# A change to a kernel

A Trainium2 kernel in Tile for eight cores. Each change is traced through the code before it is run; then its result is given, and at the end why.

## The reference

~~~python
import numpy as np
import jax
import jax.numpy as jnp
def _softmax(x, axis=-1):
    return jax.nn.softmax(x, axis=axis)
def _gelu(x):
    return jax.nn.gelu(x, approximate=True)
def _silu(x):
    return jax.nn.silu(x)
def _sigmoid(x):
    return jax.nn.sigmoid(x)
def _layernorm(x, axis=-1, eps=1e-05):
    m = jnp.mean(x, axis=axis, keepdims=True)
    v = jnp.var(x, axis=axis, keepdims=True)
    return (x - m) / jnp.sqrt(v + eps)
def _scatter_add(tgt, idx, src, axis=0):
    return tgt.at[idx].add(src)
def _segment_sum(src, seg, n):
    return jax.ops.segment_sum(src, seg, n)
kernel_name = 'mk_rec_standalone_d1_rec_r8_5ce131'
def setup_float32(seed: int=0):
    np.random.seed(seed)
    _w = jnp.asarray
    def _rec_inputs():
        import jax
        import jax.numpy as jnp
        _rk = jax.random.key(0)
        r_inputs = -0.00171016 + 1.00035 * jax.random.normal(jax.random.fold_in(_rk, 1), (512, 40, 32), jnp.float32)
        return r_inputs
    r_inputs = _rec_inputs()
    def _L0_rec_setup():
        import jax, jax.numpy as jnp
        import numpy as np
        B, F0, K = (256, 40, 32)
        CIN_SIZE = [200, 200]
        def _cin(inputs, params):
            Bb, F0_, Kk = inputs.shape
            res = inputs
            outs = []
            for wq, wk, wv, cw in params:
                x0_wk = inputs * wk
                x0_wv = inputs * wv
                xi_wq = res * wq
                phi = jnp.einsum('bfk,bgk->bkfg', x0_wk, xi_wq)
                alpha = jax.nn.softmax(phi, axis=2)
                x = alpha * jnp.transpose(x0_wv, (0, 2, 1))[:, :, :, None]
                x = x.reshape(Bb, Kk, -1)
                out = jnp.einsum('bkc,cj->bjk', x, cw[0])
                outs.append(out)
                res = out
            cat = jnp.concatenate(outs, axis=1)
            return cat.sum(axis=-1)
        key = jax.random.key(0)
        ks = jax.random.split(key, 1 + 4 * len(CIN_SIZE))
        field_num = [F0] + CIN_SIZE
        d = {'inputs': jax.random.normal(ks[0], (B, F0, K), dtype=jnp.float32)}
        for i in range(len(CIN_SIZE)):
            d[f'wq{i}'] = jax.random.normal(ks[1 + 4 * i], (1, field_num[i], K), dtype=jnp.float32) * 0.05
            d[f'wk{i}'] = jax.random.normal(ks[2 + 4 * i], (1, F0, K), dtype=jnp.float32) * 0.05
            d[f'wv{i}'] = jax.random.normal(ks[3 + 4 * i], (1, F0, K), dtype=jnp.float32) * 0.05
            lim = (6.0 / (F0 * field_num[i] + field_num[i + 1])) ** 0.5
            d[f'cw{i}'] = jax.random.uniform(ks[4 + 4 * i], (1, F0 * field_num[i], field_num[i + 1]), minval=-lim, maxval=lim, dtype=jnp.float32)
        return d
    _L0_rec_all = _L0_rec_setup()
    _L0_rec_in = {k: v for k, v in _L0_rec_all.items() if k in ('wq0', 'wk0', 'wv0', 'cw0', 'wq1', 'wk1', 'wv1', 'cw1')}
    del _L0_rec_all
    return {'r_inputs': r_inputs, 'L0_rec_wq0': _L0_rec_in['wq0'], 'L0_rec_wk0': _L0_rec_in['wk0'], 'L0_rec_wv0': _L0_rec_in['wv0'], 'L0_rec_cw0': _L0_rec_in['cw0'], 'L0_rec_wq1': _L0_rec_in['wq1'], 'L0_rec_wk1': _L0_rec_in['wk1'], 'L0_rec_wv1': _L0_rec_in['wv1'], 'L0_rec_cw1': _L0_rec_in['cw1']}
def reference_float32(r_inputs, L0_rec_wq0, L0_rec_wk0, L0_rec_wv0, L0_rec_cw0, L0_rec_wq1, L0_rec_wk1, L0_rec_wv1, L0_rec_cw1):
    import jax
    import jax.numpy as jnp
    def _L0_rec_ref(inputs, wq0, wk0, wv0, cw0, wq1, wk1, wv1, cw1):
        import jax, jax.numpy as jnp
        import numpy as np
        B, F0, K = (256, 40, 32)
        CIN_SIZE = [200, 200]
        def _cin(inputs, params):
            Bb, F0_, Kk = inputs.shape
            res = inputs
            outs = []
            for wq, wk, wv, cw in params:
                x0_wk = inputs * wk
                x0_wv = inputs * wv
                xi_wq = res * wq
                phi = jnp.einsum('bfk,bgk->bkfg', x0_wk, xi_wq)
                alpha = jax.nn.softmax(phi, axis=2)
                x = alpha * jnp.transpose(x0_wv, (0, 2, 1))[:, :, :, None]
                x = x.reshape(Bb, Kk, -1)
                out = jnp.einsum('bkc,cj->bjk', x, cw[0])
                outs.append(out)
                res = out
            cat = jnp.concatenate(outs, axis=1)
            return cat.sum(axis=-1)
        return _cin(inputs, [(wq0, wk0, wv0, cw0), (wq1, wk1, wv1, cw1)])
    y = _L0_rec_ref(r_inputs, L0_rec_wq0, L0_rec_wk0, L0_rec_wv0, L0_rec_cw0, L0_rec_wq1, L0_rec_wk1, L0_rec_wv1, L0_rec_cw1)
    return y
_drawn_inputs = setup_float32
def setup_float32(seed=0):
    import zlib
    import numpy as np
    out = dict(_drawn_inputs(seed))
    spreads = {}
    factors = {'L0_rec_wq0': 8.0, 'L0_rec_wk0': 8.0, 'L0_rec_wq1': 64.0, 'L0_rec_wk1': 64.0}
    for name, (base, spread) in spreads.items():
        noise = np.random.default_rng([zlib.crc32(name.encode()), seed]).standard_normal(out[name].shape)
        drawn = base * np.exp(spread * noise) if base else spread * noise
        out[name] = jnp.asarray(drawn.astype(out[name].dtype))
    for name, factor in factors.items():
        out[name] = (out[name] * factor).astype(out[name].dtype)
    return out
def setup_inputs():
    return {k: jnp.asarray(v).astype(jnp.bfloat16) for k, v in setup_float32(0).items()}
def reference(**inputs):
    out = reference_float32(**{k: v.astype(jnp.float32) for k, v in inputs.items()})
    return jax.tree.map(lambda v: v.astype(jnp.bfloat16), out)
~~~

## The kernel

This version passes the check below.

~~~python
import numpy as np
import concourse.bass as bass
import concourse.tile as tile
from concourse import mybir
BF = mybir.dt.bfloat16
F32 = mybir.dt.float32
AF = mybir.ActivationFunctionType
OP = mybir.AluOpType
AX = mybir.AxisListType
def input_shard_spec():
    return {"r_inputs": (("core_a", "core_b", "hbm"), None, None)}
def _consts():
    p = np.arange(128)
    kk = np.arange(16)
    c32 = np.arange(32)
    c16 = np.arange(16)
    cols = {}
    cols["I"] = np.eye(128)
    cols["mkk"] = np.repeat((p[:, None] % 16 == kk[None, :]), 10, axis=1)
    cols["mk16"] = (p[:, None] % 16 == kk[None, :])
    cols["m8"] = (np.arange(40)[None, :] % 8 == p[:, None] // 16)
    cols["SA"] = (p[:, None] % 32 == p[None, :] % 32)
    cols["SB"] = (p[:, None] % 8 == p[None, :] % 8)
    cols["SC"] = (p[:, None] % 8 == p[None, :] % 8) & (p[:, None] < 96)
    for u in range(2):
        cols[f"dK{u}"] = (c32[None, :] == u * 16 + p[:, None] % 16)
    for b2 in range(2):
        cols[f"sb{b2}"] = (c16[None, :] == (p[:, None] % 8) * 2 + b2)
    cols["Z"] = np.zeros((128, 32))
    names, arrs, off = {}, [], 0
    for n, a in cols.items():
        names[n] = (off, a.shape[1])
        arrs.append(a.astype(np.float32))
        off += a.shape[1]
    tb = np.concatenate(arrs, axis=1)
    f = {}
    f["mfj"] = (p[:, None] // 32 == np.arange(4)[None, :])
    f["sgn"] = np.where((p[:, None] // 16) % 2 == 1, -1.0, 1.0)
    f["sC"] = (p[:, None] % 32 == c16[None, :])
    fn, fa, off = {}, [], 0
    for n, a in f.items():
        fn[n] = (off, a.shape[1])
        fa.append(a.astype(np.float32))
        off += a.shape[1]
    return names, tb, fn, np.concatenate(fa, axis=1)
def kernel(tc, ins, outs):
    nc = tc.nc
    import contextlib
    import ml_dtypes
    V, S, T, G = nc.vector, nc.scalar, nc.tensor, nc.gpsimd
    Q = nc.sync
    x = ins["r_inputs"]
    out = outs[0]
    cn, ctab, fn, ftab = _consts()
    ctab_d = nc.inline_tensor(ctab.astype(ml_dtypes.bfloat16), name="ctab")
    ftab_d = nc.inline_tensor(ftab, name="ftab")
    def v(t, off, *dims, p0=0, pn=None):
        base = t[:]
        ps, pc = base.ap[0]
        pn = pc - p0 if pn is None else pn
        return bass.AP(base.tensor, base.offset + p0 * ps + off, [[ps, pn]] + [list(q) for q in dims])
    def d(t, off, *dims):
        base = t[:]
        return bass.AP(base.tensor, base.offset + off, [list(q) for q in dims])
    with contextlib.ExitStack() as es:
        P = lambda name, bufs, **kw: es.enter_context(tc.tile_pool(name=name, bufs=bufs, **kw))
        cp = P("cp", 1)
        hp = P("hp", 2)
        qp = P("qp", 2)
        ep = P("ep", 1)
        dp = P("dp", 1, space=bass.MemoryType.DRAM)
        big = P("big", 3, space=bass.MemoryType.PSUM)
        pa = P("pa", 1, space=bass.MemoryType.PSUM)
        pb = P("pb", 1, space=bass.MemoryType.PSUM)
        par = {"n": 0, "both": True}
        def bank():
            par["n"] += 1
            if par["both"] and par["n"] % 2:
                return pa.tile([128, 512], F32, name="pa")
            return pb.tile([128, 512], F32, name="pb")
        S.preload_act_table_set("natural_log_exp_and_others")
        ct = cp.tile([128, ctab.shape[1]], BF, name="ct")
        ft = cp.tile([128, ftab.shape[1]], F32, name="ft")
        xn = cp.tile([80, 32, 32], BF, name="xn")
        wn = cp.tile([80, 5, 32], BF, name="wn")
        wqn = cp.tile([100, 2, 32], BF, name="wqn")
        def C(n, p0=0, pn=128):
            o, w = cn[n]
            return ct[p0:p0 + pn, o:o + w]
        def CB(n, *dims):
            a = C(n)
            return bass.AP(a.tensor, a.offset, [list(a.ap[0])] + [list(q) for q in dims])
        def F(n, j=0, w=1):
            o, _ = fn[n]
            return ft[:, o + j:o + j + w]
        Q.dma_start(out=xn[:, 0:8, :], in_=d(x, 0, [32, 80], [2560, 8], [1, 32]))
        S.dma_start(out=ct[:], in_=ctab_d[:])
        Q.dma_start(out=wn[0:40, 0, :], in_=ins["L0_rec_wk0"][0, :, :])
        S.dma_start(out=ft[:], in_=ftab_d[:])
        Q.dma_start(out=wn[0:40, 1, :], in_=ins["L0_rec_wq0"][0, :, :])
        S.dma_start(out=wn[0:40, 3, :], in_=ins["L0_rec_wk1"][0, :, :])
        for b2 in range(2):
            Q.dma_start(out=wn[b2 * 40:b2 * 40 + 40, 2, :], in_=ins["L0_rec_wv0"][0, :, :])
        S.dma_start(out=wn[0:40, 4, :], in_=ins["L0_rec_wv1"][0, :, :])
        Q.dma_start(out=xn[:, 8:32, :], in_=d(x, 16 * 1280, [32, 80], [2560, 24], [1, 32]))
        S.dma_start(out=wqn[:], in_=d(ins["L0_rec_wq1"], 0, [32, 100], [3200, 2], [1, 32]))
        cw0a = cp.tile([128, 10, 200], BF, name="cw0a")
        cw0b = cp.tile([128, 3, 200], BF, name="cw0b")
        cw1a = cp.tile([128, 50, 200], BF, name="cw1a")
        cw1b = cp.tile([80, 20, 200], BF, name="cw1b")
        vsel = [cp.tile([128, 8, 192], BF, name=f"vsel{i}") for i in range(2)]
        dB = cp.tile([128, 32 * 160], BF, name="dB")
        qba = cp.tile([128, 32, 4, 32], BF, name="qba")
        qbb = cp.tile([128, 32, 4, 8], BF, name="qbb")
        mine = cp.tile([128, 400], BF, name="mine")
        G.memset(cw0b[96:128, :, :], 0.0)
        C0 = (0, 3, 6, 7)
        cw0 = ins["L0_rec_cw0"]
        cw1 = ins["L0_rec_cw1"]
        for fj in range(4):
            G.dma_start(out=v(cw0a, 0, [200, 10], [1, 200], p0=32 * fj, pn=32),
                        in_=d(cw0, fj * 80000, [200, 32], [8000, 10], [1, 200]))
        Bd = dp.tile([8, 40, 200], BF, name="Bd")
        G.dma_start(out=d(Bd, 0, [200, 40], [8000, 8], [1, 200]), in_=d(cw0, 6400, [8000, 40], [200, 8], [1, 200]))
        for c in range(4):
            o, n = (0, 600) if c < 3 else (400, 200)
            G.dma_start(out=v(cw0b, o, [1, n], p0=32 * c, pn=32),
                        in_=d(Bd, C0[c] * 200 + o, [2000, 4], [8000, 8], [1, n]))
        for t in vsel:
            G.memset(t[:], 0.0)
        G.memset(mine[:], 0.0)
        Vd = dp.tile([4, 4, 40, 128], BF, name="Vd")
        Wd = dp.tile([4, 4, 4, 4, 384], BF, name="Wd")
        Qd = [dp.tile([8, 128, 200], BF, name=f"Qd{h}") for h in range(4)]
        Rd = [dp.tile([128, 200], BF, name=f"Rd{q}") for q in range(16)]
        Xd = [dp.tile([16, 64, 200], BF, name=f"Xd{h}") for h in range(4)]
        wt = {}
        def weights0():
            wd = hp.tile([40, 4, 2, 8, 16], BF, name="wd", tag="xd", bufs=1)
            V.tensor_copy(v(wd, 0, [128, 4], [16, 8], [1, 16]), v(wn, 0, [16, 4], [0, 8], [1, 16], pn=40))
            V.tensor_copy(v(wd, 512, [128, 4], [16, 8], [1, 16]), v(wn, 96, [16, 4], [0, 8], [1, 16], pn=40))
            wis = bank()
            for wi, w in enumerate((0, 2)):
                for i in range(4):
                    kh, b2 = divmod(i, 2)
                    T.matmul(wis[32 * i:32 * i + 32, wi * 40:wi * 40 + 40], lhsT=v(wd, (w * 2 + kh) * 128, [1, 32]),
                             rhs=C("I", 0, 40)[:, 0:40], start=True, stop=True, skip_group_check=True)
            wks = cp.tile([128, 2, 40], F32, name="wks")
            V.tensor_scalar(wks[:], v(wis, 0, [40, 2], [1, 40]), F("sgn"), None, OP.mult)
            wps = bank()
            for w in (1, 3):
                for kh in range(2):
                    T.matmul(wps[:, (w * 2 + kh) * 40:(w * 2 + kh) * 40 + 40], lhsT=v(wd, (w * 2 + kh) * 128, [1, 128]),
                             rhs=C("I", 0, 40)[:, 0:40], start=True, stop=True)
            wq0s = cp.tile([128, 2, 2, 40], BF, name="wq0s")
            V.tensor_scalar(wq0s[:], v(wps, 80, [40, 2], [0, 2], [1, 40]), F("sgn"), None, OP.mult)
            wv1m = cp.tile([128, 2, 2, 2, 40], BF, name="wv1m")
            for g in range(2):
                V.tensor_tensor(wv1m[:, g], v(wps, 240, [40, 2], [0, 2], [1, 40]), CB("m8", [0, 2], [0, 2], [1, 40]), OP.mult)
            wt.update(wks=wks, wq0s=wq0s, wv1m=wv1m)
        def weights1():
            wqd = hp.tile([100, 2, 2, 16, 8], BF, name="wqd", tag="xd", bufs=1)
            V.tensor_copy(v(wqd, 0, [128, 4], [8, 16], [1, 8]), v(wqn, 0, [16, 4], [1, 16], [0, 8]))
            wqp = bank()
            for gh in range(2):
                for kh in range(2):
                    T.matmul(wqp[:, kh * 200 + gh * 100:kh * 200 + gh * 100 + 100], lhsT=v(wqd, (gh * 2 + kh) * 128, [1, 128]),
                             rhs=C("I", 0, 100)[:, 0:100], start=True, stop=True)
            wq1r = cp.tile([128, 400], BF, name="wq1r")
            V.tensor_copy(wq1r[:], wqp[:, 0:400])
            wt["wq1r"] = wq1r
        st = {}
        def vload(h0, n):
            for h in range(h0, h0 + n):
                vn = hp.tile([80, 2, 16, 8], BF, name="vn")
                V.tensor_tensor(v(vn, 0, [128, 2], [1, 8], [8, 16]), v(xn, h * 256, [16, 2], [32, 8], [1, 16]),
                                v(wn, 64, [16, 2], [0, 8], [1, 16]), OP.mult)
                Q.dma_start(out=d(Vd, h * 20480, [128, 80], [10240, 2], [1, 128]), in_=vn[:])
            for c in range(4):
                Q.dma_start(out=d(Wd, c * 24576 + h0 * 1536, [384, n * 4], [6144, 4], [1, 384]),
                            in_=d(Vd, h0 * 20480 + C0[c] * 128, [5120, n * 4], [1280, 4], [1, 384]))
        def vread(h):
            vxa = hp.tile([128, 4, 10, 128], BF, name="vxa", bufs=1)
            for i in range(4):
                Q.dma_start(out=v(vxa, i * 1280, [1, 1280]), in_=d(Vd, h * 20480 + i * 5120, [1280, 4], [0, 32], [1, 1280]))
            vxb = hp.tile([128, 4, 384], BF, name="vxb", bufs=1)
            Q.dma_start(out=v(vxb, 0, [1, 1536]), in_=d(Wd, h * 1536, [6144, 16], [0, 8], [1, 1536]))
            st["vx", h] = vxa, vxb
        def prep(h):
            wks, wq0s = wt["wks"], wt["wq0s"]
            xd = hp.tile([80, 8, 2, 8, 16], BF, name="xd", tag="xd", bufs=1)
            V.tensor_copy(v(xd, 0, [128, 16], [16, 8], [1, 16]), v(xn, h * 256, [16, 16], [0, 8], [1, 16]))
            xi = bank()
            for g in range(8):
                for i in range(4):
                    kh, b2 = divmod(i, 2)
                    T.matmul(xi[32 * i:32 * i + 32, g * 40:g * 40 + 40], lhsT=v(xd, (g * 2 + kh) * 128, [1, 32]),
                             rhs=C("I", 0, 80)[:, b2 * 40:b2 * 40 + 40], start=True, stop=True, skip_group_check=True)
            xr = hp.tile([128, 32, 40], BF, name="xr", bufs=4)
            q0 = hp.tile([128, 32, 40], BF, name="q0", bufs=1)
            a0s = hp.tile([128, 8, 40], BF, name="a0s", bufs=1)
            a1d = hp.tile([128, 8, 40, 2], BF, name="a1d", bufs=4)
            for l in range(2):
                tmp = hp.tile([128, 8, 40], F32, name="atmp", bufs=1)
                V.tensor_tensor(tmp[:], v(xi, 0, [40, 8], [1, 40]), v(wks, l * 40, [0, 8], [1, 40]), OP.mult)
                mx = hp.tile([128, 8], F32, name="amx", bufs=2)
                V.tensor_reduce(mx[:], tmp[:], AX.X, OP.max)
                if l == 0:
                    V.tensor_tensor(a0s[:], tmp[:], v(mx, 0, [1, 8], [0, 40]), OP.subtract)
                else:
                    V.tensor_tensor(a1d[:], v(tmp, 0, [40, 8], [1, 40], [0, 2]), v(mx, 0, [1, 8], [0, 40], [0, 2]), OP.subtract)
            for u in range(2):
                L = big.tile([128, 2, 512], F32, name="big")
                for w in range(16):
                    g, i = divmod(u * 16 + w, 4)
                    kh, b2 = divmod(i, 2)
                    T.matmul(L[:, w // 8, w % 8 * 40:w % 8 * 40 + 40], lhsT=v(xd, (g * 2 + kh) * 128, [1, 128]),
                             rhs=C("I", 0, 80)[:, b2 * 40:b2 * 40 + 40], start=True, stop=True, skip_group_check=True)
                S.copy(v(xr, u * 640, [320, 2], [1, 320]), v(L, 0, [512, 2], [1, 320]))
                V.tensor_tensor(v(q0, u * 640, [160, 4], [1, 160]), v(xr, u * 640, [160, 4], [1, 160]),
                                v(wq0s, 0, [0, 4], [1, 160]), OP.mult)
            yield
            ab = bank()
            for i in range(4):
                for fj in range(4):
                    T.matmul(ab[32 * fj:32 * fj + 32, i * 80:i * 80 + 80], lhsT=C("I")[:, 32 * i:32 * i + 32],
                             rhs=v(a0s, fj * 10, [40, 8], [1, 10]), start=True, stop=True, skip_group_check=True)
            aB = hp.tile([128, 8, 4, 10], BF, name="aB", bufs=1)
            V.tensor_copy(v(aB, 0, [10, 4], [40, 8], [1, 10]), v(ab, 0, [80, 4], [10, 8], [1, 10]))
            st["xr", h], st["a1d", h] = xr, a1d
            st["e0", h] = (ep.tile([128, 4, 10, 128], BF, name="e0a", bufs=2), ep.tile([128, 4, 3, 128], BF, name="e0b", bufs=2))
            for hh in range(2):
                V.tensor_tensor(v(dB, hh * 2560, [160, 16], [10, 16], [1, 10]), v(aB, hh * 160, [10, 16], [0, 16], [1, 10]),
                                CB("mkk", [0, 16], [10, 16], [1, 10]), OP.mult)
                for fj in range(4):
                    V.tensor_scalar(v(qba, hh * 2048 + fj * 32, [128, 16], [1, 32]), v(q0, hh * 640, [40, 16], [1, 32]),
                                    F("mfj", fj), 0.0, OP.mult, OP.max)
                for fj in range(4):
                    V.tensor_scalar(v(qbb, hh * 512 + fj * 8, [32, 16], [1, 8]), v(q0, hh * 640 + 32, [40, 16], [1, 8]),
                                    F("mfj", fj), 0.0, OP.mult, OP.max)
            yield
        def l0unit(h, hh, u):
            e0a, e0b = st["e0", h]
            L = big.tile([128, 2, 512], F32, name="big")
            if u < 4:
                i = u
                for j in range(2):
                    for w in range(2):
                        blk = (hh * 4 + j * 2 + w) * 4 + i
                        T.matmul(v(L, j * 512 + w, [32, 10], [2, 16]), lhsT=v(qba, blk * 128, [1, 128]),
                                 rhs=v(dB, blk * 160, [1, 10], [10, 16]), start=True, stop=True, skip_group_check=True)
                S.activation(v(e0a, i * 1280 + hh * 4, [2, 2], [8, 160], [1, 2]), v(L, 0, [512, 2], [2, 160], [1, 2]), AF.Exp)
            else:
                for i in range(4):
                    for g in range(4):
                        blk = (hh * 4 + g) * 4 + i
                        for c in range(4):
                            T.matmul(v(L, i * 256 + g, [64, 3], [4, 16], p0=32 * c, pn=32), lhsT=v(qbb, blk * 32, [1, 32]),
                                     rhs=v(dB, blk * 160 + C0[c], [1, 3], [10, 16]), start=True, stop=True, skip_group_check=True)
                S.activation(v(e0b, hh * 4, [384, 4], [8, 48], [1, 4]), v(L, 0, [256, 4], [4, 48], [1, 4]), AF.Exp)
        def l0rest(h):
            e0a, e0b = st["e0", h]
            vxa, vxb = st["vx", h]
            wq1r = wt["wq1r"]
            r0 = hp.tile([128, 2, 512], BF, name="r0", bufs=1)
            for ty in range(2):
                sp = bank()
                nf = 10 if ty == 0 else 3
                for f in range(nf):
                    m = C("SA") if ty == 0 else C("SC" if f < 2 else "SB")
                    src = v(e0a, f * 128, [1280, 4], [1, 128]) if ty == 0 else v(e0b, f * 128, [384, 4], [1, 128])
                    T.matmul(sp[:], lhsT=m, rhs=src, start=(f == 0), stop=(f == nf - 1))
                    if f in (2, 5) and ty == 0:
                        yield
                yield
                S.activation(sp[:], sp[:], AF.Ln)
                S.activation(r0[:, ty, :], sp[:], AF.Exp, scale=-1.0)
            def norm(i):
                V.tensor_tensor(e0a[:, i], e0a[:, i], v(r0, i * 128, [0, 10], [1, 128]), OP.mult)
                V.tensor_tensor(e0a[:, i], e0a[:, i], vxa[:, i], OP.mult)
            for i in range(4):
                norm(i)
                if i == 0:
                    V.tensor_tensor(e0b[:], e0b[:], v(r0, 512, [128, 4], [0, 3], [1, 128]), OP.mult)
                    V.tensor_tensor(e0b[:], e0b[:], v(vxb, 0, [384, 4], [1, 384]), OP.mult)
            yield
            o0 = hp.tile([128, 4, 200], BF, name="o0", bufs=1)
            qs = hp.tile([128, 4, 2, 200], BF, name="qs", bufs=1)
            for i2 in range(2):
                O = bank()
                for w in range(2):
                    i = i2 * 2 + w
                    for n in range(13):
                        l, r = (e0a[:, i, n, :], cw0a[:, n, :]) if n < 10 else (e0b[:, i, n - 10, :], cw0b[:, n - 10, :])
                        T.matmul(O[:, w * 200:w * 200 + 200], lhsT=l, rhs=r, start=(n == 0), stop=(n == 12), skip_group_check=True)
                        if n == 6:
                            yield
                    yield
                V.tensor_copy(o0[:, 2 * i2:2 * i2 + 2, :], v(O, 0, [200, 2], [1, 200]))
                qq = hp.tile([128, 2, 200], BF, name="qq", bufs=1)
                V.tensor_tensor(qq[:], o0[:, 2 * i2:2 * i2 + 2, :], v(wq1r, i2 * 200, [0, 2], [1, 200]), OP.mult)
                V.tensor_scalar(v(qs, i2 * 800, [400, 2], [1, 200]), qq[:], 0.0, None, OP.max)
                V.tensor_scalar(v(qs, i2 * 800 + 200, [400, 2], [1, 200]), qq[:], -1.0, 0.0, OP.mult, OP.max)
            Q.dma_start(out=d(Qd[h], 0, [200, 128], [25600, 8], [1, 200]), in_=v(qs, 0, [200, 8], [1, 200]))
            q1 = hp.tile([128, 8, 200], BF, name="q1")
            Q.dma_start(out=v(q1, 0, [1, 1600]), in_=d(Qd[h], 0, [1600, 128], [1, 1600]))
            st["q1", h] = q1
            yield
            pp = bank()
            for i in range(4):
                T.matmul(pp[32 * h:32 * h + 16, 0:200], lhsT=C(f"sb{i % 2}"), rhs=o0[:, i, :], start=(i == 0), stop=(i == 3))
            V.tensor_copy(mine[32 * h:32 * h + 16, 0:200], pp[32 * h:32 * h + 16, 0:200])
        def l1pre(q):
            h, ql = divmod(q, 4)
            a1d, xr = st["a1d", h], st["xr", h]
            d1 = qp.tile([128, 2, 40, 16], BF, name="d1")
            V.tensor_tensor(v(d1, 0, [16, 80], [2, 8], [1, 2]), v(a1d, ql * 160, [2, 80], [0, 8], [1, 2]),
                            CB("mk16", [0, 80], [2, 8], [1, 2]), OP.mult)
            st["d1", q] = d1
            st["e1", q] = ep.tile([128, 2, 4, 5, 200], BF, name="e1", bufs=3)
        def l1pair(q, n):
            h, ql = divmod(q, 4)
            q1, d1, e1 = st["q1", h], st["d1", q], st["e1", q]
            def lmm(o, g, i, f5):
                T.matmul(o, lhsT=v(d1, g * 640 + f5 * 128, [1, 128], p0=32 * i, pn=32),
                         rhs=v(q1, (ql * 2 + g) * 200, [1, 200], p0=32 * i, pn=32), start=True, stop=True, skip_group_check=True)
            Ls = [big.tile([128, 2, 512], F32, name="big") for _ in range(2)]
            for f in range(2):
                for i in range(4):
                    g, f5 = (n // 2, n % 2 * 2 + f) if n < 4 else (f, 4)
                    lmm(Ls[i // 2][:, i % 2, f * 200:f * 200 + 200], g, i, f5)
            for j in range(2):
                if n < 4:
                    S.activation(v(e1, n // 2 * 4000 + j * 2000 + n % 2 * 400, [1000, 2], [1, 400]),
                                 v(Ls[j], 0, [512, 2], [1, 400]), AF.Exp)
                else:
                    S.activation(v(e1, j * 2000 + 800, [1000, 2], [4000, 2], [1, 200]),
                                 v(Ls[j], 0, [512, 2], [200, 2], [1, 200]), AF.Exp)
        def l1S(q):
            e1 = st["e1", q]
            sp = pa.tile([128, 512], F32, name="pa")
            for f5 in range(5):
                for b2 in range(2):
                    for t in range(4):
                        T.matmul(sp[32 * t:32 * t + 32, 0:200], lhsT=C(f"dK{b2}"),
                                 rhs=v(e1, (t * 2 + b2) * 1000 + f5 * 200, [1, 200]),
                                 start=(f5 == 0 and b2 == 0), stop=(f5 == 4 and b2 == 1), skip_group_check=True)
            st["sp", q] = sp
        def l1r(q):
            sp = st["sp", q]
            S.activation(sp[:, 0:200], sp[:, 0:200], AF.Ln)
            r1 = qp.tile([128, 200], BF, name="r1")
            S.activation(r1[:], sp[:, 0:200], AF.Exp, scale=-1.0)
            Q.dma_start(out=d(Rd[q], 0, [200, 8], [1600, 16], [1, 200]), in_=r1[:])
            rr = qp.tile([128, 8, 200], BF, name="rr")
            Q.dma_start(out=v(rr, 0, [1, 1600]), in_=d(Rd[q], 0, [0, 8], [1600, 16], [1, 1600]))
            st["rr", q] = rr
        def l1norm(q):
            h, ql = divmod(q, 4)
            e1, rr, vs = st["e1", q], st["rr", q], vsel[q % 2]
            V.tensor_tensor(v(vs, 0, [192, 8], [40, 5], [1, 8]), v(st["xr", h], ql * 320, [40, 8], [8, 5], [1, 8]),
                            v(wt["wv1m"], 0, [40, 8], [8, 5], [1, 8]), OP.mult)
            for t in range(4):
                V.tensor_tensor(v(e1, t * 2000, [1000, 2], [200, 5], [1, 200]), v(e1, t * 2000, [1000, 2], [200, 5], [1, 200]),
                                v(rr, t * 400, [200, 2], [0, 5], [1, 200]), OP.mult)
        def l1k(q):
            h, ql = divmod(q, 4)
            e1, vs = st["e1", q], vsel[q % 2]
            kp = pa.tile([128, 512], F32, name="pa")
            for f5 in range(4):
                for kh in range(2):
                    for b in range(4):
                        blk = b // 2 * 4 + kh * 2 + b % 2
                        T.matmul(kp[32 * b:32 * b + 32, 0:200], lhsT=v(vs, blk * 192 + f5 * 32, [1, 32]),
                                 rhs=v(e1, blk * 1000 + f5 * 200, [1, 200]),
                                 start=(f5 == 0 and kh == 0), stop=(f5 == 3 and kh == 1), skip_group_check=True)
            for kh in range(2):
                for b in range(4):
                    blk = b // 2 * 4 + kh * 2 + b % 2
                    T.matmul(kp[32 * b:32 * b + 32, 200:400], lhsT=v(vs, blk * 192 + 160, [1, 32]),
                             rhs=v(e1, blk * 1000 + 800, [1, 200]),
                             start=(kh == 0), stop=(kh == 1), skip_group_check=True)
            xs = qp.tile([128, 2, 200], BF, name="xs")
            V.tensor_copy(xs[:], kp[:, 0:400].rearrange("p (a b) -> p a b", a=2))
            for a in range(2):
                Q.dma_start(out=d(Xd[h], ql * 4 * 12800 + a * 6400, [12800, 4], [1, 6400]), in_=xs[:, a, :])
        def fin(h):
            xa = hp.tile([128, 16, 50], BF, name="xa", bufs=1)
            xb = hp.tile([80, 16, 20], BF, name="xb", bufs=1)
            Q.dma_start(out=v(xa, 0, [50, 16], [1, 50]), in_=d(Xd[h], 0, [50, 128], [12800, 16], [1, 50]))
            Q.dma_start(out=v(xb, 0, [20, 16], [1, 20]), in_=d(Xd[h], 6400, [20, 80], [12800, 16], [1, 20]))
            yield
            fp = bank()
            for i in range(4):
                T.matmul(fp[32 * i:32 * i + 32, 0:200], lhsT=C("Z"), rhs=cw1a[:, 0, :], start=True, stop=False, skip_group_check=True)
            seq = [[("a", c) for c in range(50) if c % 4 == i] + [("b", c) for c in range(20) if c % 4 == i] for i in range(4)]
            for n in range(max(len(s) for s in seq)):
                for i in range(4):
                    if n >= len(seq[i]):
                        continue
                    ty, c = seq[i][n]
                    if ty == "a":
                        lhsT, rhs = v(xa, c, [50, 16]), cw1a[:, c, :]
                    else:
                        lhsT, rhs = v(xb, c, [20, 16]), cw1b[:, c, :]
                    T.matmul(fp[32 * i:32 * i + 16, 0:200], lhsT=lhsT, rhs=rhs, start=False, stop=(n == len(seq[i]) - 1),
                             skip_group_check=True)
                if n % 6 == 5:
                    yield
            yield
            fs = hp.tile([128, 200], F32, name="fs", bufs=1)
            V.tensor_copy(fs[:], fp[:, 0:200])
            f2 = bank()
            T.matmul(f2[32 * h:32 * h + 16, 0:200], lhsT=F("sC", 0, 16), rhs=fs[:], start=True, stop=True)
            V.tensor_copy(mine[32 * h:32 * h + 16, 200:400], f2[32 * h:32 * h + 16, 0:200])
        B = []
        def bstep():
            while B:
                try:
                    next(B[0])
                    return
                except StopIteration:
                    B.pop(0)
        def run(g):
            for _ in g:
                pass
        def units(h):
            return [(h, hh, u) for hh in range(2) for u in range(5)]
        weights0()
        run(prep(0))
        for u in units(0):
            l0unit(*u)
        vload(0, 1)
        vread(0)
        weights1()
        run(l0rest(0))
        run(prep(1))
        for u in units(1):
            l0unit(*u)
        vload(1, 3)
        vread(1)
        G.dma_start(out=v(cw1a, 0, [1, 10000]), in_=d(cw1, 0, [10000, 128], [1, 10000]))
        G.dma_start(out=v(cw1b, 0, [1, 4000]), in_=d(cw1, 32 * 40000, [4000, 80], [1, 4000]))
        r1g = l0rest(1)
        for _ in range(5):
            next(r1g)
        run(prep(2))
        for u in units(2):
            l0unit(*u)
        def late(h):
            vread(h)
            yield from l0rest(h)
        B.extend([r1g, prep(3), late(2), late(3), fin(0), fin(1)])
        with tc.manual_schedule(engines={mybir.EngineType.PE, mybir.EngineType.Activation}):
            par["both"] = False
            us = []
            for q in range(16):
                l1pre(q)
                for s in range(5):
                    l1pair(q, s)
                    if s == 0 and q > 0:
                        l1S(q - 1)
                        if q > 1:
                            l1norm(q - 2)
                    elif s == 3 and q > 1:
                        l1k(q - 2)
                    else:
                        bstep()
                    if s == 1 and q > 0:
                        l1r(q - 1)
                    if us:
                        for _ in range(2):
                            l0unit(*us.pop(0))
                        bstep()
                    if q == 4 and s == 0:
                        us = units(3)
            par["both"] = True
            l1S(15)
            l1norm(14)
            l1r(15)
            l1k(14)
            l1norm(15)
            while B:
                bstep()
            run(fin(2))
            l1k(15)
            run(fin(3))
        every = hp.tile([128, 8, 400], BF, name="every", tag="vxa", bufs=1)
        with tc.collective(replica_groups=[list(range(8))], shared_outs=[every[:]], sems=1) as cc:
            (recv,) = cc.sems
            cc.remote_dma_broadcast_einops(every[:], mine[:], remote_sem=recv, repeat="R p f -> S p R f")
            cc.wait_inc(recv, 16, acquire=[every[:]])
        for h in range(4):
            nc.sync.dma_start(out=d(out, h * 16 * 400, [400, 16], [64 * 400, 8], [1, 400]),
                              in_=v(every, 0, [400, 8], [1, 400], p0=32 * h, pn=16))
~~~

## The check

Each version is built for the chip and then run in the instruction-level simulator with its race detector on. The run must end, and the outputs must be finite and agree with the reference within bounds. A version can fail by a data race, a semaphore race, a deadlock, NaN or inf, wrong values, a read of memory that it has not written, or a refusal by the build. The simulator fills memory that was never written with NaN and refuses most reads of bytes that still belong to an earlier tile. Tile gives a tile its slot at its first write; tiles of one tag take their slots in the order in which the code first writes them, while other ready work may be reordered; a deadlock over slots is found when the kernel is built. The race detector takes semaphore waits and drains, with what follows from them, as order. Queue order serves between TensorE's matmuls and transposes, except in the row-tile case below; on another engine it does not order a compute instruction's write after an earlier compute instruction's read, whatever the distance. It also counts as data races, when nothing orders them, two engines on one PSUM bank and 32-partition quadrant, reads included; two matmuls from different row tiles of one tiling mode into one bank and quadrant; and two Pool instructions in which different Q7 cores both read or both write the same 16 partitions, the cores being counted from each operand's start partition. A wait on an engine's compute instruction covers its earlier compute instructions. Most reads of SBUF or PSUM bytes last written under another tensor's name are refused, padding included.

## Change 1, to the kernel above

~~~diff
--- before.py
+++ after.py
@@ -72,12 +72,13 @@
         big = P("big", 3, space=bass.MemoryType.PSUM)
         pa = P("pa", 1, space=bass.MemoryType.PSUM)
         pb = P("pb", 1, space=bass.MemoryType.PSUM)
-        par = {"n": 0, "both": True}
-        def bank():
-            par["n"] += 1
-            if par["both"] and par["n"] % 2:
-                return pa.tile([128, 512], F32, name="pa")
+        def bankA():
+            return pa.tile([128, 512], F32, name="pa")
+        def bankB():
             return pb.tile([128, 512], F32, name="pb")
+        def bankL():
+            t = big.tile([128, 2, 512], F32, name="big")
+            return t[:, 0, :]
         S.preload_act_table_set("natural_log_exp_and_others")
         ct = cp.tile([128, ctab.shape[1]], BF, name="ct")
         ft = cp.tile([128, ftab.shape[1]], F32, name="ft")
@@ -96,27 +97,30 @@
         Q.dma_start(out=xn[:, 0:8, :], in_=d(x, 0, [32, 80], [2560, 8], [1, 32]))
         S.dma_start(out=ct[:], in_=ctab_d[:])
         Q.dma_start(out=wn[0:40, 0, :], in_=ins["L0_rec_wk0"][0, :, :])
-        S.dma_start(out=ft[:], in_=ftab_d[:])
-        Q.dma_start(out=wn[0:40, 1, :], in_=ins["L0_rec_wq0"][0, :, :])
+        S.dma_start(out=wn[0:40, 1, :], in_=ins["L0_rec_wq0"][0, :, :])
+        Q.dma_start(out=ft[:], in_=ftab_d[:])
         S.dma_start(out=wn[0:40, 3, :], in_=ins["L0_rec_wk1"][0, :, :])
-        for b2 in range(2):
-            Q.dma_start(out=wn[b2 * 40:b2 * 40 + 40, 2, :], in_=ins["L0_rec_wv0"][0, :, :])
+        Q.dma_start(out=wn[0:40, 2, :], in_=ins["L0_rec_wv0"][0, :, :])
         S.dma_start(out=wn[0:40, 4, :], in_=ins["L0_rec_wv1"][0, :, :])
+        Q.dma_start(out=wn[40:80, 2, :], in_=ins["L0_rec_wv0"][0, :, :])
+        S.dma_start(out=wqn[:], in_=d(ins["L0_rec_wq1"], 0, [32, 100], [3200, 2], [1, 32]))
         Q.dma_start(out=xn[:, 8:32, :], in_=d(x, 16 * 1280, [32, 80], [2560, 24], [1, 32]))
-        S.dma_start(out=wqn[:], in_=d(ins["L0_rec_wq1"], 0, [32, 100], [3200, 2], [1, 32]))
         cw0a = cp.tile([128, 10, 200], BF, name="cw0a")
         cw0b = cp.tile([128, 3, 200], BF, name="cw0b")
         cw1a = cp.tile([128, 50, 200], BF, name="cw1a")
         cw1b = cp.tile([80, 20, 200], BF, name="cw1b")
         vsel = [cp.tile([128, 8, 192], BF, name=f"vsel{i}") for i in range(2)]
         dB = cp.tile([128, 32 * 160], BF, name="dB")
-        qba = cp.tile([128, 32, 4, 32], BF, name="qba")
+        qn = cp.tile([128, 32, 40], BF, name="qn")
         qbb = cp.tile([128, 32, 4, 8], BF, name="qbb")
         mine = cp.tile([128, 400], BF, name="mine")
-        G.memset(cw0b[96:128, :, :], 0.0)
         C0 = (0, 3, 6, 7)
         cw0 = ins["L0_rec_cw0"]
         cw1 = ins["L0_rec_cw1"]
+        G.memset(cw0b[96:128, :, :], 0.0)
+        for t in vsel:
+            G.memset(t[:], 0.0)
+        G.memset(mine[:], 0.0)
         for fj in range(4):
             G.dma_start(out=v(cw0a, 0, [200, 10], [1, 200], p0=32 * fj, pn=32),
                         in_=d(cw0, fj * 80000, [200, 32], [8000, 10], [1, 200]))
@@ -126,9 +130,6 @@
             o, n = (0, 600) if c < 3 else (400, 200)
             G.dma_start(out=v(cw0b, o, [1, n], p0=32 * c, pn=32),
                         in_=d(Bd, C0[c] * 200 + o, [2000, 4], [8000, 8], [1, n]))
-        for t in vsel:
-            G.memset(t[:], 0.0)
-        G.memset(mine[:], 0.0)
         Vd = dp.tile([4, 4, 40, 128], BF, name="Vd")
         Wd = dp.tile([4, 4, 4, 4, 384], BF, name="Wd")
         Qd = [dp.tile([8, 128, 200], BF, name=f"Qd{h}") for h in range(4)]
@@ -139,7 +140,7 @@
             wd = hp.tile([40, 4, 2, 8, 16], BF, name="wd", tag="xd", bufs=1)
             V.tensor_copy(v(wd, 0, [128, 4], [16, 8], [1, 16]), v(wn, 0, [16, 4], [0, 8], [1, 16], pn=40))
             V.tensor_copy(v(wd, 512, [128, 4], [16, 8], [1, 16]), v(wn, 96, [16, 4], [0, 8], [1, 16], pn=40))
-            wis = bank()
+            wis = bankA()
             for wi, w in enumerate((0, 2)):
                 for i in range(4):
                     kh, b2 = divmod(i, 2)
@@ -147,7 +148,7 @@
                              rhs=C("I", 0, 40)[:, 0:40], start=True, stop=True, skip_group_check=True)
             wks = cp.tile([128, 2, 40], F32, name="wks")
             V.tensor_scalar(wks[:], v(wis, 0, [40, 2], [1, 40]), F("sgn"), None, OP.mult)
-            wps = bank()
+            wps = bankB()
             for w in (1, 3):
                 for kh in range(2):
                     T.matmul(wps[:, (w * 2 + kh) * 40:(w * 2 + kh) * 40 + 40], lhsT=v(wd, (w * 2 + kh) * 128, [1, 128]),
@@ -161,7 +162,7 @@
         def weights1():
             wqd = hp.tile([100, 2, 2, 16, 8], BF, name="wqd", tag="xd", bufs=1)
             V.tensor_copy(v(wqd, 0, [128, 4], [8, 16], [1, 8]), v(wqn, 0, [16, 4], [1, 16], [0, 8]))
-            wqp = bank()
+            wqp = bankA()
             for gh in range(2):
                 for kh in range(2):
                     T.matmul(wqp[:, kh * 200 + gh * 100:kh * 200 + gh * 100 + 100], lhsT=v(wqd, (gh * 2 + kh) * 128, [1, 128]),
@@ -186,11 +187,11 @@
             vxb = hp.tile([128, 4, 384], BF, name="vxb", bufs=1)
             Q.dma_start(out=v(vxb, 0, [1, 1536]), in_=d(Wd, h * 1536, [6144, 16], [0, 8], [1, 1536]))
             st["vx", h] = vxa, vxb
-        def prep(h):
+        def prep(h, first=False):
             wks, wq0s = wt["wks"], wt["wq0s"]
             xd = hp.tile([80, 8, 2, 8, 16], BF, name="xd", tag="xd", bufs=1)
             V.tensor_copy(v(xd, 0, [128, 16], [16, 8], [1, 16]), v(xn, h * 256, [16, 16], [0, 8], [1, 16]))
-            xi = bank()
+            xi = bankA()
             for g in range(8):
                 for i in range(4):
                     kh, b2 = divmod(i, 2)
@@ -200,7 +201,7 @@
             q0 = hp.tile([128, 32, 40], BF, name="q0", bufs=1)
             a0s = hp.tile([128, 8, 40], BF, name="a0s", bufs=1)
             a1d = hp.tile([128, 8, 40, 2], BF, name="a1d", bufs=4)
-            for l in range(2):
+            def amake(l):
                 tmp = hp.tile([128, 8, 40], F32, name="atmp", bufs=1)
                 V.tensor_tensor(tmp[:], v(xi, 0, [40, 8], [1, 40]), v(wks, l * 40, [0, 8], [1, 40]), OP.mult)
                 mx = hp.tile([128, 8], F32, name="amx", bufs=2)
@@ -209,6 +210,9 @@
                     V.tensor_tensor(a0s[:], tmp[:], v(mx, 0, [1, 8], [0, 40]), OP.subtract)
                 else:
                     V.tensor_tensor(a1d[:], v(tmp, 0, [40, 8], [1, 40], [0, 2]), v(mx, 0, [1, 8], [0, 40], [0, 2]), OP.subtract)
+            amake(0)
+            if not first:
+                amake(1)
             for u in range(2):
                 L = big.tile([128, 2, 512], F32, name="big")
                 for w in range(16):
@@ -220,7 +224,7 @@
                 V.tensor_tensor(v(q0, u * 640, [160, 4], [1, 160]), v(xr, u * 640, [160, 4], [1, 160]),
                                 v(wq0s, 0, [0, 4], [1, 160]), OP.mult)
             yield
-            ab = bank()
+            ab = bankB()
             for i in range(4):
                 for fj in range(4):
                     T.matmul(ab[32 * fj:32 * fj + 32, i * 80:i * 80 + 80], lhsT=C("I")[:, 32 * i:32 * i + 32],
@@ -232,12 +236,12 @@
             for hh in range(2):
                 V.tensor_tensor(v(dB, hh * 2560, [160, 16], [10, 16], [1, 10]), v(aB, hh * 160, [10, 16], [0, 16], [1, 10]),
                                 CB("mkk", [0, 16], [10, 16], [1, 10]), OP.mult)
-                for fj in range(4):
-                    V.tensor_scalar(v(qba, hh * 2048 + fj * 32, [128, 16], [1, 32]), v(q0, hh * 640, [40, 16], [1, 32]),
-                                    F("mfj", fj), 0.0, OP.mult, OP.max)
+                V.tensor_scalar(v(qn, hh * 640, [1, 640]), v(q0, hh * 640, [1, 640]), 0.0, None, OP.max)
                 for fj in range(4):
                     V.tensor_scalar(v(qbb, hh * 512 + fj * 8, [32, 16], [1, 8]), v(q0, hh * 640 + 32, [40, 16], [1, 8]),
                                     F("mfj", fj), 0.0, OP.mult, OP.max)
+            if first:
+                amake(1)
             yield
         def l0unit(h, hh, u):
             e0a, e0b = st["e0", h]
@@ -247,8 +251,11 @@
                 for j in range(2):
                     for w in range(2):
                         blk = (hh * 4 + j * 2 + w) * 4 + i
-                        T.matmul(v(L, j * 512 + w, [32, 10], [2, 16]), lhsT=v(qba, blk * 128, [1, 128]),
-                                 rhs=v(dB, blk * 160, [1, 10], [10, 16]), start=True, stop=True, skip_group_check=True)
+                        for fj in range(4):
+                            T.matmul(v(L, j * 512 + w, [32, 10], [2, 16], p0=32 * fj, pn=32),
+                                     lhsT=v(qn, blk * 40, [1, 32], p0=32 * fj, pn=32),
+                                     rhs=v(dB, blk * 160, [1, 10], [10, 16], p0=32 * fj, pn=32),
+                                     start=True, stop=True, skip_group_check=True)
                 S.activation(v(e0a, i * 1280 + hh * 4, [2, 2], [8, 160], [1, 2]), v(L, 0, [512, 2], [2, 160], [1, 2]), AF.Exp)
             else:
                 for i in range(4):
@@ -258,55 +265,69 @@
                             T.matmul(v(L, i * 256 + g, [64, 3], [4, 16], p0=32 * c, pn=32), lhsT=v(qbb, blk * 32, [1, 32]),
                                      rhs=v(dB, blk * 160 + C0[c], [1, 3], [10, 16]), start=True, stop=True, skip_group_check=True)
                 S.activation(v(e0b, hh * 4, [384, 4], [8, 48], [1, 4]), v(L, 0, [256, 4], [4, 48], [1, 4]), AF.Exp)
-        def l0rest(h):
+        def l0rest(h, first=False):
             e0a, e0b = st["e0", h]
             vxa, vxb = st["vx", h]
             wq1r = wt["wq1r"]
+            bk = bankL if first else bankB
             r0 = hp.tile([128, 2, 512], BF, name="r0", bufs=1)
             for ty in range(2):
-                sp = bank()
+                sp = bk() if ty else bankB()
                 nf = 10 if ty == 0 else 3
                 for f in range(nf):
                     m = C("SA") if ty == 0 else C("SC" if f < 2 else "SB")
                     src = v(e0a, f * 128, [1280, 4], [1, 128]) if ty == 0 else v(e0b, f * 128, [384, 4], [1, 128])
-                    T.matmul(sp[:], lhsT=m, rhs=src, start=(f == 0), stop=(f == nf - 1))
+                    T.matmul(v(sp, 0, [1, 512]), lhsT=m, rhs=src, start=(f == 0), stop=(f == nf - 1), skip_group_check=True)
                     if f in (2, 5) and ty == 0:
                         yield
                 yield
-                S.activation(sp[:], sp[:], AF.Ln)
-                S.activation(r0[:, ty, :], sp[:], AF.Exp, scale=-1.0)
+                S.activation(v(sp, 0, [1, 512]), v(sp, 0, [1, 512]), AF.Ln)
+                S.activation(r0[:, ty, :], v(sp, 0, [1, 512]), AF.Exp, scale=-1.0)
             def norm(i):
                 V.tensor_tensor(e0a[:, i], e0a[:, i], v(r0, i * 128, [0, 10], [1, 128]), OP.mult)
                 V.tensor_tensor(e0a[:, i], e0a[:, i], vxa[:, i], OP.mult)
-            for i in range(4):
-                norm(i)
-                if i == 0:
-                    V.tensor_tensor(e0b[:], e0b[:], v(r0, 512, [128, 4], [0, 3], [1, 128]), OP.mult)
-                    V.tensor_tensor(e0b[:], e0b[:], v(vxb, 0, [384, 4], [1, 384]), OP.mult)
-            yield
             o0 = hp.tile([128, 4, 200], BF, name="o0", bufs=1)
             qs = hp.tile([128, 4, 2, 200], BF, name="qs", bufs=1)
-            for i2 in range(2):
-                O = bank()
-                for w in range(2):
-                    i = i2 * 2 + w
-                    for n in range(13):
-                        l, r = (e0a[:, i, n, :], cw0a[:, n, :]) if n < 10 else (e0b[:, i, n - 10, :], cw0b[:, n - 10, :])
-                        T.matmul(O[:, w * 200:w * 200 + 200], lhsT=l, rhs=r, start=(n == 0), stop=(n == 12), skip_group_check=True)
-                        if n == 6:
-                            yield
-                    yield
-                V.tensor_copy(o0[:, 2 * i2:2 * i2 + 2, :], v(O, 0, [200, 2], [1, 200]))
-                qq = hp.tile([128, 2, 200], BF, name="qq", bufs=1)
-                V.tensor_tensor(qq[:], o0[:, 2 * i2:2 * i2 + 2, :], v(wq1r, i2 * 200, [0, 2], [1, 200]), OP.mult)
-                V.tensor_scalar(v(qs, i2 * 800, [400, 2], [1, 200]), qq[:], 0.0, None, OP.max)
-                V.tensor_scalar(v(qs, i2 * 800 + 200, [400, 2], [1, 200]), qq[:], -1.0, 0.0, OP.mult, OP.max)
-            Q.dma_start(out=d(Qd[h], 0, [200, 128], [25600, 8], [1, 200]), in_=v(qs, 0, [200, 8], [1, 200]))
-            q1 = hp.tile([128, 8, 200], BF, name="q1")
-            Q.dma_start(out=v(q1, 0, [1, 1600]), in_=d(Qd[h], 0, [1600, 128], [1, 1600]))
-            st["q1", h] = q1
-            yield
-            pp = bank()
+            Os = {}
+            def contract(i, n0, n1):
+                i2, w = divmod(i, 2)
+                if n0 == 0 and w == 0:
+                    Os[i2] = bk() if i2 else bankB()
+                O = Os[i2]
+                for n in range(n0, n1):
+                    l, r = (e0a[:, i, n, :], cw0a[:, n, :]) if n < 10 else (e0b[:, i, n - 10, :], cw0b[:, n - 10, :])
+                    T.matmul(v(O, w * 200, [1, 200]), lhsT=l, rhs=r, start=(n == 0), stop=(n == 12), skip_group_check=True)
+                if n1 == 13 and w == 1:
+                    V.tensor_copy(o0[:, 2 * i2:2 * i2 + 2, :], v(O, 0, [200, 2], [1, 200]))
+                    qq = hp.tile([128, 2, 200], BF, name="qq", bufs=1)
+                    V.tensor_tensor(qq[:], o0[:, 2 * i2:2 * i2 + 2, :], v(wq1r, i2 * 200, [0, 2], [1, 200]), OP.mult)
+                    V.tensor_scalar(v(qs, i2 * 800, [400, 2], [1, 200]), qq[:], 0.0, None, OP.max)
+                    V.tensor_scalar(v(qs, i2 * 800 + 200, [400, 2], [1, 200]), qq[:], -1.0, 0.0, OP.mult, OP.max)
+                    Q.dma_start(out=d(Qd[h], i2 * 102400, [200, 128], [25600, 4], [1, 200]), in_=v(qs, i2 * 800, [200, 4], [1, 200]))
+                    Q.dma_start(out=v(st["q1", h], 0, [1, 1600], p0=64 * i2, pn=64), in_=d(Qd[h], i2 * 102400, [1600, 64], [1, 1600]))
+            st["q1", h] = hp.tile([128, 8, 200], BF, name="q1")
+            norm(0)
+            V.tensor_tensor(e0b[:], e0b[:], v(r0, 512, [128, 4], [0, 3], [1, 128]), OP.mult)
+            yield
+            V.tensor_tensor(e0b[:], e0b[:], v(vxb, 0, [384, 4], [1, 384]), OP.mult)
+            norm(1)
+            yield
+            norm(2)
+            contract(0, 0, 7)
+            yield
+            contract(0, 7, 13)
+            yield
+            norm(3)
+            contract(1, 0, 7)
+            yield
+            contract(1, 7, 13)
+            yield
+            for i in (2, 3):
+                contract(i, 0, 7)
+                yield
+                contract(i, 7, 13)
+                yield
+            pp = bankB()
             for i in range(4):
                 T.matmul(pp[32 * h:32 * h + 16, 0:200], lhsT=C(f"sb{i % 2}"), rhs=o0[:, i, :], start=(i == 0), stop=(i == 3))
             V.tensor_copy(mine[32 * h:32 * h + 16, 0:200], pp[32 * h:32 * h + 16, 0:200])
@@ -390,7 +411,7 @@
             Q.dma_start(out=v(xa, 0, [50, 16], [1, 50]), in_=d(Xd[h], 0, [50, 128], [12800, 16], [1, 50]))
             Q.dma_start(out=v(xb, 0, [20, 16], [1, 20]), in_=d(Xd[h], 6400, [20, 80], [12800, 16], [1, 20]))
             yield
-            fp = bank()
+            fp = bankB()
             for i in range(4):
                 T.matmul(fp[32 * i:32 * i + 32, 0:200], lhsT=C("Z"), rhs=cw1a[:, 0, :], start=True, stop=False, skip_group_check=True)
             seq = [[("a", c) for c in range(50) if c % 4 == i] + [("b", c) for c in range(20) if c % 4 == i] for i in range(4)]
@@ -410,7 +431,7 @@
             yield
             fs = hp.tile([128, 200], F32, name="fs", bufs=1)
             V.tensor_copy(fs[:], fp[:, 0:200])
-            f2 = bank()
+            f2 = bankB()
             T.matmul(f2[32 * h:32 * h + 16, 0:200], lhsT=F("sC", 0, 16), rhs=fs[:], start=True, stop=True)
             V.tensor_copy(mine[32 * h:32 * h + 16, 200:400], f2[32 * h:32 * h + 16, 0:200])
         B = []
@@ -427,35 +448,39 @@
         def units(h):
             return [(h, hh, u) for hh in range(2) for u in range(5)]
         weights0()
-        run(prep(0))
+        vload(0, 1)
+        vread(0)
+        run(prep(0, True))
         for u in units(0):
             l0unit(*u)
-        vload(0, 1)
-        vread(0)
         weights1()
-        run(l0rest(0))
+        run(l0rest(0, True))
         run(prep(1))
         for u in units(1):
             l0unit(*u)
         vload(1, 3)
         vread(1)
-        G.dma_start(out=v(cw1a, 0, [1, 10000]), in_=d(cw1, 0, [10000, 128], [1, 10000]))
-        G.dma_start(out=v(cw1b, 0, [1, 4000]), in_=d(cw1, 32 * 40000, [4000, 80], [1, 4000]))
         r1g = l0rest(1)
-        for _ in range(5):
+        for _ in range(6):
             next(r1g)
-        run(prep(2))
-        for u in units(2):
-            l0unit(*u)
         def late(h):
             vread(h)
+            while ("u", h) not in st:
+                yield
             yield from l0rest(h)
-        B.extend([r1g, prep(3), late(2), late(3), fin(0), fin(1)])
+        def loadw():
+            for n in range(5):
+                G.dma_start(out=v(cw1a, n * 2000, [1, 2000]), in_=d(cw1, n * 2000, [10000, 128], [1, 2000]))
+                yield
+            G.dma_start(out=v(cw1b, 0, [1, 4000]), in_=d(cw1, 32 * 40000, [4000, 80], [1, 4000]))
+        B.extend([prep(2), r1g, prep(3), late(2), late(3), fin(0), fin(1)])
+        lw = loadw()
         with tc.manual_schedule(engines={mybir.EngineType.PE, mybir.EngineType.Activation}):
-            par["both"] = False
             us = []
             for q in range(16):
                 l1pre(q)
+                if 3 <= q < 9:
+                    next(lw, None)
                 for s in range(5):
                     l1pair(q, s)
                     if s == 0 and q > 0:
@@ -470,11 +495,13 @@
                         l1r(q - 1)
                     if us:
                         for _ in range(2):
+                            st["u", us[0][0]] = len(us) == 1 or st.pop(("u", us[0][0]), 0)
+                            if len(us) > 1:
+                                st.pop(("u", us[0][0]))
                             l0unit(*us.pop(0))
                         bstep()
-                    if q == 4 and s == 0:
-                        us = units(3)
-            par["both"] = True
+                    if (q, s) in ((1, 0), (3, 2)):
+                        us = units(2 + q // 2)
             l1S(15)
             l1norm(14)
             l1r(15)
~~~

### Trace

1. The diff, hunk by hunk.
 - `bank()` becomes `bankA` (tag pa), `bankB` (tag pb) and `bankL` (bank 0 of a `big` tile).
 - Input DMAs are reshuffled between the SP and ACT queues, and the Pool memsets move earlier.
 - `qba` becomes `qn` [128, 32, 40]. `dB`, `qn` and `qbb` are single `cp` tiles.
 - `prep` gets `amake` and a `first` flag. `l0unit` does four 32-row matmuls for each old 128-row one.
 - `l0rest` is re-cut into more yields, and the `Qd`/`q1` DMAs are split in halves.
 - `prep(2)` goes into `B`. `units(2)` and `units(3)` are fed through `us`. `late` gates on `("u", h)`. `cw1` loads come through `loadw`.

2. Is `bankL` legal, since it returns an access pattern and not a tile? Its users go through `v(sp, ...)`, which takes `t[:]`, `base.ap[0]` and `base.offset`. `d(x, ...)` applies the same `[:]` to `x`, itself an AP. Partition step 1024, offset 0, 512 fp32: exactly one bank.

3. DMA reshuffle: every slice of `wn`, `wqn`, `xn`, `ft` still has one writer. `wn[0:40, 2]` and `wn[40:80, 2]` are both loaded. Closed.

4. Row tiles in `l0unit`. `lhsT` and `rhs` start at `p0=32 * fj`, and the output is at `p0=32 * fj`. Row tile fj therefore writes quadrant fj only, so no two row tiles meet in one bank and quadrant. Nothing accumulates, since every matmul has `start=True, stop=True`. The old `qba` was `max(q0 * mfj, 0)`, zero outside rows 32fj..32fj+31. The new contraction over those 32 rows of `max(q0, 0)` is the same sum. Index check: blk 31 reads `qn` at 1240..1271 of 1280. Values agree.

5. Halved `Qd`: i2=1 writes from 102400 = 4*25600 and reads 64 rows of 1600 from 102400 into partitions 64..127. 64*1600 = 102400, so each half reads only what it wrote.

6. Does `prep` on pa deadlock against `l1S`/`l1r` inside the manually ordered region? That needs a `prep` first step between `l1S(q-1)` at s=0 and `l1r(q-1)` at s=1. The `bstep` sequence must be run by hand, and it also decides a second question: `prep(3)` overwrites `dB`, `qn` and `qbb`, so has every unit of h=2 been emitted by then?

7. Yields of `l0rest`: f=2 (1), f=5 (2), after ty 0 (3), after ty 1 (4), after `norm(0)` (5), after `norm(1)` (6), contracts of i=0 (7, 8), i=1 (9, 10), i=2 (11, 12), i=3 (13, 14). Then `pp` and the end. `for _ in range(6): next(r1g)` leaves 7..14. `prep` has two yields: the first precedes the `ab` matmuls, and the writes of `dB`, `qn`, `qbb` lie between first and second.

8. Running q=0, where every s takes the `else: bstep()` branch and `us` is empty: s0 `prep(2)` first step; s1 its second step (`dB`, `qn`, `qbb` for h=2); s2 `prep(2)` stops and r1g reaches 7; s3 8; s4 9.

9. Running q=1.
 - s0: `l1S(0)`, no `bstep`; the closing test sets `us = units(2)`.
 - s1: `bstep` 10, `l1r(0)`, units 0 and 1, `bstep` 11.
 - s2: `bstep` 12, units 2 and 3, `bstep` 13.
 - s3: `q > 1` is false, so `bstep` 14; units 4 and 5; then `bstep` ends r1g (`pp`), pops it, and runs the first step of `prep(3)`.
 - s4: `l1pair(1, 4)`, then `bstep` first, which runs the second step of `prep(3)`, and only afterwards units 6 and 7.
 - q=2, s0: units 8 and 9.

10. The pa question of step 6: `prep(3)` takes pa at q=1 s3, after `l1r(0)` at s1 and before `l1S(1)` at q=2 s0. `prep(2)` takes it at q=0. No cycle there.

11. The second question does not close. At q=1 s4 the code has emitted six of the ten units of h=2: (hh 0, u 0..4) and (hh 1, u 0). The second step of `prep(3)` then writes both halves: `V.tensor_tensor(v(dB, hh * 2560, ...))`, `V.tensor_scalar(v(qn, hh * 640, ...))` and `qbb`. Units 6..9 of h=2, that is (hh 1, u 1..4), come later in code and read `v(qn, blk * 40, ...)`, `qbb` and `v(dB, blk * 160, ...)`. They get h=3's operands and store into `st["e0", 2]`.

12. Does anything hold `prep(3)` back? The only gate is in `late`: `while ("u", h) not in st`. `prep(3)` sits in `B` before it and tests nothing. The tiles are single `cp` allocations, so h=2 and h=3 share bytes. Tile orders the write after the six earlier PE reads and the later four reads after the write: it preserves program order faithfully, so there is no race and no stall, only the wrong data. PE itself is held in program order by `manual_schedule`.

13. Size of the error. For h=2, hh=1, `e0a` for i=1..3 and all of `e0b` hold h=3's exponentials, multiplied by h=2's `vxa`/`vxb`. `l0rest` normalises them consistently, so everything is finite and the softmax is valid, but for other samples. With `wq0` and `wk0` scaled by 8, phi has a spread near 0.16 with heavy tails, so alpha is off by some 20 percent for those rows. That error goes into `o0`, into `mine`, and through `q1` into layer 1, where scaled `wq1`/`wk1` amplify it. The numerical bounds are not printed.

14. Remaining places. `late(2)` starts `l0rest` at q=2 s0, after the last unit sets `("u", 2)`. `units(3)` begin at q=3 s3, well after `prep(3)`. `late(3)` starts at q=4 s4 and runs to q=9. `loadw` finishes `cw1b` at q=8, and `fin(0)` starts only at q=9, so `cw1a`/`cw1b` are written before being read. `q1` for h=3 is loaded during q=8 and 9, before q=12 uses it. `e0` with `bufs=2`: h=3 reuses h=1's slot, and r1g's last reads were emitted at q=1 s3. None of these fails.

15. Weighing: the overwrite in step 11 is fixed by code order and occurs on every schedule. No race, cycle or unwritten read was found ahead of it, and the mixed values stay finite. The forecast is finite outputs that differ from the reference for the h=2 rows; the remaining doubt is how loose the bounds are.

Verdict before the run: it gives wrong values (chance of passing: 5 in 100).

### Result

The version gave wrong values.

~~~text
AssertionError: relative error 1.145400e-01 > 2e-2
assert 0.11454002060938204 < 0.02
~~~

## Trying a fix

Step 11 of the trace names the fault: `prep(3)` overwrites `dB`, `qn` and `qbb` before units 6 to 9 of h=2. Their wrong samples explain the relative error of 1.145400e-01 against 2e-2. The second step needs a gate; gating the first would move `bankA()` between `l1S(1)` and `l1r(1)`.

~~~diff
--- before.py
+++ after.py
@@ -225,4 +225,6 @@
                                 v(wq0s, 0, [0, 4], [1, 160]), OP.mult)
             yield
+            while h == 3 and ("u", 2) not in st:
+                yield
             ab = bankB()
             for i in range(4):
~~~

The first step of `prep(3)` stays at q=1 s3; its second moves to q=2 s0, behind units 8 and 9, and takes only `bankB()`. `prep(3)` ends at q=2 s1, before `units(3)` at q=3 s3. `late(3)` starts at q=5 s1 and ends at q=9 s4, before q=12 needs `q1`. `fin(0)` follows the `cw1b` load. The remaining risk is a second value fault under the first, which the index checks make unlikely. Chance of passing: 92 in 100.

The patched version passed the check.

The pass confirms that the gate cures the wrong operands and that the second step of `prep(3)`, in its new place, closes no slot cycle; the patched version was not run on a chip. It gives up writing h=3's operands ahead of the last units of h=2, and `late(2)` starts its `l0rest` one `bstep` later. `prep(2)` needs no gate, because `units(1)` is emitted before the region.

## Why change 1 failed

The deciding rule comes from the code and the language: conflicting accesses to one tile keep the order in which they are written, so one set of `dB`, `qn` and `qbb` has to be fully read before the next `prep` writes it. In the passing kernel above, `run(prep(2))` and the whole `units(2)` loop stood before the region, so `prep(3)` in `B` found nothing left to read. A chip would compute the same wrong values, since the program itself names the wrong operands.

The trace in hindsight. The forecast was right, by the real cause. Step 11 decided it, on the count in steps 7 to 9, which holds on recounting. Step 1 is wrong that `l0rest` is re-cut into more yields: it has 14 before the change and 14 after it, one more among the `norm` calls and one fewer after them, because the last contraction and the `q1` load now stand in one step; nothing later rests on this. One detail in step 14 is false: "`q1` for h=3 is loaded during q=8 and 9". The first half goes with `contract(1, 7, 13)`, reached at q=7 s=4, and the second at q=9 s=1; q=12 is still later, so the close stands. The "some 20 percent" in step 13 was a guess, and that step left the bounds open; the result settles that the error exceeds them. Step 10's finding of no pa cycle holds for the failing version's timing. The patched version leaves the first step of `prep(3)` at that place, so the finding carries over to it.

To carry over. When a preparation step that fills single-buffered tiles moves into a queue of generators, count the queue's steps against the remaining readers of the previous contents. Where a gate then delays that step, recheck which PSUM slot is held at its new place.
